# A change to a kernel

A Trainium2 kernel in raw Bass. Each change is traced through the code before it is run; then its result is given, and at the end why.

## The inputs

The reference program's inputs, by name, type and shape:

~~~text
x: float32 [16, 128, 128]
ctx_1024: float32 [16, 128, 128]
mask_BxS2_bf1: bool [16, 128]
L0_xattn_W_Q: float32 [128, 128]
L0_xattn_W_K: float32 [128, 128]
L0_xattn_W_V: float32 [128, 128]
L0_xattn_W_O: float32 [128, 128]
L0_ffn_rhs: float32 [128, 128]
L1_xattn_Wq: float32 [128, 128]
L1_xattn_bq: float32 [128]
L1_xattn_Wk: float32 [128, 128]
L1_xattn_bk: float32 [128]
L1_xattn_Wv: float32 [128, 128]
L1_xattn_bv: float32 [128]
L1_xattn_Wo: float32 [128, 128]
L1_xattn_bo: float32 [128]
L1_ffn_router_w: float32 [128, 8]
L1_ffn_w_gate: float32 [8, 128, 64]
L1_ffn_w_up: float32 [8, 128, 64]
L1_ffn_w_down: float32 [8, 64, 128]
L1_ffn_ws_gate: float32 [128, 128]
L1_ffn_ws_up: float32 [128, 128]
L1_ffn_ws_down: float32 [128, 128]
~~~

## The kernel

This version passes the check below. Parts that the changes do not touch are left out, as marked.

~~~python
from contextlib import ExitStack
import numpy as np
import concourse.bass as bass
from concourse import mybir
F32 = mybir.dt.float32
F32R = mybir.dt.float32r
BF16 = mybir.dt.bfloat16
U8 = mybir.dt.uint8
ALU = mybir.AluOpType
ACT = mybir.ActivationFunctionType
AX = mybir.AxisListType
B, S, D = 16, 128, 128
GB = 4
NG = B // GB
T = GB * S
H0, DH0 = 8, 16
H1, DH1 = 16, 8
NE, FE, FS = 8, 64, 128
NC = NE * FE // 128
NB = NC + 1
# ... lines 21 to 25 left out
PACK = [("ident", 128), ("wq0", 128), ("wk0", 128), ("wv01", 256), ("mask0", 4), ("mask1", 4),
        ("bq1", 1), ("bk1", 1), ("bv1", 1), ("wo0", 128), ("rhsT", 128), ("wq1", 128), ("wk1", 128), ("wo1", 128),
        ("bo1", 128), ("maskM", 4), ("tri", 64), ("rowM", GB * 4),
        ("router", 8), ("down", NB * 128),
        ("selW", NC * 128), ("gate", NB * 128), ("up", NB * 128)]
COL = {}
_at = 0
for _n, _w in PACK:
    COL[_n] = (_at, _at + _w)
    _at += _w
NPACK = _at
# ... lines 37 to 43 stand in the diff
    "C2": [f"max{u}" for u in range(2, 16, 4)] + [f"s{u}" for u in range(2, 16, 3)] + ["OT", "lgT", "U0", "U2", "U4"],
    "C3": [f"max{u}" for u in range(3, 16, 4)] + ["AV01", "O1p", "U1", "U3"],
    "D": ["MT", "AV23", "WtT", "W0", "W1", "W2", "W3"],
}
BANK_OF = {use: bank for bank, uses in BANK_USES.items() for use in uses}
def upto(g, use):
    uses = BANK_USES[BANK_OF[use]]
    return g * len(uses) + uses.index(use) + 1
def first_group(g):
    return isinstance(g, int) and g == 0
def wait(eng, sem, value):
    if not (isinstance(value, int) and value <= 0):
        eng.wait_ge(sem, value)
def build(nc, x_d, ctx_d, mask_d, pack_d, out_d):
    with ExitStack() as stack:
        def sb(name, shape, dt=F32):
            return stack.enter_context(nc.sbuf_tensor(name, shape, dt))
        def sem(name):
            return stack.enter_context(nc.semaphore(name))
# ... lines 63 to 66 left out
        down = const("down").rearrange("p (c d) -> p c d", c=NB)
# ... lines 68 to 71 left out
        guH = sb("guH", [128, 2, NB, 128], F32R)
        guL = sb("guL", [128, 2, NB, 128], F32R)
# ... lines 74 to 87 left out
        xin, ctx = sb("xin", [128, GB, D]), sb("ctx", [128, GB, D])
# ... lines 89 to 92 left out
        lnve, lnrs, lnnm = ([sb(f"{n}{i}", [128, GB]) for i in range(4)] for n in ("lnve", "lnrs", "lnnm"))
        lnx = [sb(f"lnx{i}", [128, GB, D]) for i in (0, 1, 3)]
        lnx.insert(2, lnx[0])
        lnT0, ctxT, cfT = (sb(n, [128, T]) for n in ("lnT0", "ctxT", "cfT"))
        lnT2 = lnT0
# ... lines 98 to 106 left out
        x1, x2, xb, x3, y3 = (sb(n, [128, GB, D]) for n in ("x1", "x2", "xb", "x3", "y3"))
# ... lines 108 to 122 left out
        raw_sel, raw_gu = raw[:, 0:NC * 128], raw[:, NC * 128:(NC + 2 * NB) * 128]
# ... lines 124 to 133 left out
        sg = [sb(f"sg{i}", [128, T]) for i in range(2)]
        hid = [sb(f"hid{i}", [128, T]) for i in range(2)]
        psA = stack.enter_context(nc.psum_tensor("psA", [128, 1024], F32))
        bank = {"A0": psA[:, 0:512], "A1": psA[:, 512:1024]}
        for n in ("C0", "C1", "C2", "C3", "D", "O"):
# ... lines 139 to 141 left out
            elif n != "C1":
                bank[n] = stack.enter_context(nc.psum_tensor("ps" + n, [128, 512], F32))[:, :]
        def scores0(g, b):
            return psC if first_group(g) and b % 2 else psA
        k_stack, q_stack = (nc.dram_tensor(n, (3 * D, T), F32).ap() for n in ("k_stack", "q_stack"))
        k_part, q_part = (a.rearrange("(p s) t -> s p t", s=3) for a in (k_stack, q_stack))
        full = {b: sem(f"full_{b}") for b in BANK_USES}
        drained = {b: sem(f"drained_{b}") for b in BANK_USES}
        s_pack = [sem(f"s_pack{i}") for i in range(4)]
        s_mask, s_x, s_ctx, s_mk, s_out = sem("s_mask"), sem("s_x"), sem("s_ctx"), sem("s_mk"), sem("s_out")
        zeroed = sem("zeroed")
# ... lines 153 to 162 stand in the diff
                                                                                  "qg1_dma", "ones1_ready"))
        k_written, q_written, ks1_dma = sem("k_written"), sem("q_written"), sem("ks1_dma")
        qs1_dma = [sem(f"qs1_dma{i}") for i in range(2)]
        rec1, av_even = sem("rec1"), sem("av_even")
        t3h_ready = sem("t3h_ready")
        tks = {n: sem("tk_" + n) for n in ("max", "exp", "sum", "rec", "p", "gt", "ge", "mix", "max2", "rank", "w")}
        wxh_ready = sem("wxh_ready")
        hid_ready, y_drained = sem("hid_ready"), sem("y_drained")
        down_done = sem("down_done")
# ... lines 172 to 182 left out
        def has_next(g):
            return not (isinstance(g, int) and g == NG - 1)
        @block.sync
        def _(sp):
            def load_x(g):
                if not first_group(g):
                    sp.wait_ge(drained["A0"], upto(g - 1, "O0p"))
                sp.dma_start(xin[:], x_d[bass.ts(g, GB)].rearrange("b t d -> t b d")).then_inc(s_x, 16)
            def load_ctx(g):
                if not first_group(g):
                    sp.wait_ge(full["A0"], upto(g - 1, "cfT"))
# ... lines 194 to 196 left out
            def keys_out(g):
# ... lines 198 to 200 left out
                sp.wait_ge(drained["A1"], upto(g, "K1"))
# ... lines 202 to 205 left out
            def queries_out(g):
# ... lines 207 to 212 left out
                sp.wait_ge(drained["A0"], upto(g, "Q1"))
                sp.dma_start(q_part[2], Ql1[:].bitcast(F32)).then_inc(q_written, 16)
            def queries_in(g, b):
                if b == 0:
                    sp.wait_ge(q_written, 48 * g + 48)
                if b >= 2:
                    use = f"s{4 * b - 5}"
                    sp.wait_ge(full[BANK_OF[use]], upto(g, use))
                src = q_stack.rearrange("(w j r) t -> j r w t", w=4, j=4)
                for j in range(4):
                    sp.dma_start(QS1[24 * j:24 * j + 24, b % 2, :, j].bitcast(F32),
                                 src[j][:, :, 128 * b:128 * b + 128]).then_inc(qs1_dma[b % 2], 16)
# ... lines 225 to 236 left out
            def stage_a(g):
                keys_out(g)
                if has_next(g):
                    load_ctx(g + 1)
                keys_in(g)
                if has_next(g):
                    load_x(g + 1)
                if first_group(g):
# ... lines 245 to 260 left out
        def _(pool):
# ... lines 262 to 267 left out
            def rstd(i, g):
                pool.wait_ge(ln[i]["var"], g + 1)
                p.tensor_tensor(lnrs[i][:], lnve[i][:], nhalf[:], ALU.pow).then_inc(ln[i]["rstd"], 1)
            def masks(g):
                pool.wait_ge(mk["row"], g + 1)
                wait(pool, mk["fill"], g * GB)
                p.tensor_tensor(omk[:], ones[:].unsqueeze(1).to_broadcast([128, GB, 128]), mrow[:], ALU.subtract)
                p.tensor_tensor(mdiag[:], mrow[:], ident.unsqueeze(1).to_broadcast([128, GB, 128]),
                                ALU.mult).then_inc(mk["diag"], 1)
            def headsum(g, b):
# ... lines 278 to 280 left out
                if b >= 2 or not first_group(g):
                    pool.wait_ge(hrec_ready, n - 1)
                p.tensor_tensor(hs[:, 0:4], e[:, 0:4], e[:, 4:8], ALU.add).then_inc(hs_step, 1)
                pool.wait_ge(hs_step, 2 * n + 1)
                p.tensor_tensor(hs[:, 4:6], hs[:, 0:2], hs[:, 2:4], ALU.add).then_inc(hs_step, 1)
                pool.wait_ge(hs_step, 2 * n + 2)
                p.tensor_tensor(hsum[b % 2][:], hs[:, 4], hs[:, 5], ALU.add).then_inc(hsum_ready, 1)
            def bias_residual(g):
                pool.wait_ge(x2_ready, g + 1)
                pool.wait_ge(cst["cb"], 1)
                if not first_group(g):
                    pool.wait_ge(drained["C3"], upto(g - 1, "O1p"))
                p.tensor_tensor(xb[:], x2[:], cb1[:].unsqueeze(1).to_broadcast([128, GB, D]), ALU.add).then_inc(xb_ready, 1)
            def stage_a(g):
                pool.wait_ge(zeroed, 1)
                p.memset(ones[:], 1.0).then_inc(cst["ones"], 1)
                rstd(0, g)
# ... lines 298 to 310 left out
                rstd(1, g)
                rstd(2, g)
                rstd(0, g + 1)
                bias_residual(g)
            def both(g):
# ... lines 316 to 318 left out
                rstd(3, g - 1)
                rstd(1, g)
                if has_next(g):
                    rstd(0, g + 1)
                rstd(2, g)
                bias_residual(g)
            def stage_c(m):
                rstd(3, m)
            skewed(pool, stage_a, both, stage_c)
        @block.scalar
        def _(act):
            a = nc.scalar
            def wfull(use, g):
                act.wait_ge(full[BANK_OF[use]], upto(g, use))
            def normalize(i, src, g):
                act.wait_ge(ln[i]["shift"], g + 1)
                if i == 0:
                    wait(act, full["A1"], prev(g, "lnT2"))
                elif i == 1:
# ... lines 338 to 344 stand in the diff
            def prev(g, use):
                return 0 if first_group(g) else upto(g - 1, use)
            def a1_ln(g):
                act.wait_ge(s_x, 16 * g + 16)
                normalize(0, xin, g)
            def a1_t(g):
                wfull("lnT0", g)
                a.copy(lnT0[:], bank["A0"]).then_inc(drained["A0"], 1)
                wfull("ctxT", g)
                a.copy(ctxT[:], bank["A1"]).then_inc(drained["A1"], 1)
            def a1_q(g):
                wfull("Q0", g)
                wait(act, biased0, GB * g)
                for j in range(4):
# ... lines 359 to 368 stand in the diff
                if b >= 2 or not first_group(g):
                    act.wait_ge(av0, n - 1)
                a.activation(E0[b % 2][:].rearrange("p h q -> p (h q)"), scores0(g, b)[:, :], ACT.Exp, scale=0.25).then_inc(exp0, 1)
            def a3_o0(g):
                act.wait_ge(av0, GB * g + GB)
                wait(act, full["A0"], prev(g, "O0p"))
                a.copy(O0T[:], bank["O"]).then_inc(o0_drained, 1)
            def a3_ctx(g):
                wfull("cfT", g)
                wait(act, full["A1"], prev(g, "K1"))
                a.copy(cfT[:], bank["A0"]).then_inc(drained["A0"], 1)
            def a3_k1(g):
                wfull("K1", g)
                wait(act, k_written, 48 * g)
                a.activation(Kh1[:], bank["A1"], ACT.Identity, bias=const("bk1")).then_inc(kh1_ready, 1)
# ... lines 384 to 387 left out
            def a3_v1(g):
                wfull("V1", g)
                act.wait_ge(mk["four"], g + 1)
                if first_group(g):
                    act.wait_ge(cst["vs"], 1)
                for b in range(GB):
                    dst = bass.AP(tensor=VS1[:].tensor, offset=b * H1 * 64,
                                  ap=[[GB * H1 * 64, 128], [4 * 64, 4], [72, 4], [1, DH1]])
                    src = bank["A0"][:, 128 * b:128 * b + 128].rearrange("p (w j d) -> p w j d", w=4, j=4)
                    ins = a.activation(dst, src, ACT.Copy, scale=mkeep4[:, b:b + 1])
                ins.then_inc(drained["A0"], 1)
            def a3_t2(g):
                wfull("lnT2", g)
                a.copy(lnT2[:], bank["A1"]).then_inc(drained["A1"], 1)
            def a3_q1(g):
                wfull("Q1", g)
                wait(act, q_written, 48 * g)
                wait(act, qg1_dma, 64 * g)
                a.activation(Qh1[:], bank["A0"], ACT.Identity, bias=const("bq1")).then_inc(qh1_ready, 1)
            def c1_exp(m, u):
                use = f"s{u}"
                wfull(use, m)
                if u == 8:
                    act.wait_ge(av_even, 2 * m + 1)
                elif u == 12:
                    act.wait_ge(full["C3"], upto(m, "AV01"))
                a.activation(E1[u // 4 % 2][:, u % 4].rearrange("p j q -> p (j q)"), bank[BANK_OF[use]], ACT.Exp,
                             scale=SCALE1).then_inc(drained[BANK_OF[use]], 1)
            def c1_out(m, half):
                use = ("AV01", "AV23")[half]
                wfull(use, m)
                a.copy(OU[:, 2 * half:2 * half + 2].rearrange("p b w q -> p (b w q)"),
                       bank[BANK_OF[use]]).then_inc(drained[BANK_OF[use]], 1)
            def c2_oT(m):
                wfull("OT", m)
                a.copy(O1T[:], bank["C2"]).then_inc(drained["C2"], 1)
            def c2_ln(m):
                normalize(3, x3, m)
            def c2_t(m):
                wfull("T3", m)
                a.copy(T3h[:], bank["C0"]).then_inc(t3h_ready, 1)
            def c2_router(m):
                wfull("lg", m)
                a.copy(lgs[0:NE, :], bank["C1"][0:NE, :]).then_inc(drained["C1"], 1)
            def c2_exp(m):
                act.wait_ge(drained["C2"], upto(m, "lgT"))
                a.activation(tke[:], tke[:], ACT.Exp).then_inc(tks["exp"], 1)
            def c2_w(m):
                wfull("WtT", m)
                a.copy(Wx[0:NE, :], bank["D"][0:NE, :]).then_inc(wxh_ready, 1)
            def c2_silu(m, i):
                wfull(f"G{i}", m)
                if i >= 2:
                    last = "U0" if i == 2 else f"W{i - 3}"
                    act.wait_ge(drained[BANK_OF[last]], upto(m, last))
                a.activation(sg[i % 2][:], bank[BANK_OF[f"G{i}"]], ACT.Silu).then_inc(drained[BANK_OF[f"G{i}"]], 1)
            act.wait_ge(s_pack[0], 16)
            a.copy(identr[:], ident).then_inc(cst["act"], 1)
            def late_constants():
# ... lines 447 to 449 left out
                a.copy(routerH[:], const("router"))
                a.copy(guH[:].rearrange("p k c f -> p (k c f)"), raw_gu)
                a.copy(rowM[:], const("rowM"))
                a.copy(selW[:].rearrange("p c k -> p (c k)"), raw_sel).then_inc(cst["whi"], 1)
            def stage_a(g):
                a1_ln(g)
                a1_t(g)
# ... lines 457 to 465 left out
                a3_k1(g)
                a3_v1(g)
                normalize(1, x1, g)
                a3_km(g)
                normalize(2, x2, g)
# ... lines 471 to 480 stand in the diff
                    for u in range(begin, end):
                        c1_exp(m, u)
                a2_exp(g, 0)
                a2_exp(g, 1)
                exps(0, 5)
# ... lines 486 to 495 left out
                a3_k1(g)
# ... lines 497 to 499 left out
                normalize(1, x1, g)
# ... lines 501 to 503 left out
                c2_silu(m, 0)
                c2_silu(m, 1)
                c2_w(m)
                normalize(2, x2, g)
                c2_silu(m, 2)
# ... lines 509 to 517 stand in the diff
                    if u == 11:
                        c1_out(m, 0)
                c1_out(m, 1)
                c2_oT(m)
                c2_ln(m)
                c2_t(m)
                c2_router(m)
                c2_exp(m)
                c2_silu(m, 0)
                c2_silu(m, 1)
                c2_w(m)
                for i in range(2, NB):
                    c2_silu(m, i)
            skewed(act, stage_a, both, stage_c)
        @block.vector
        def _(dve):
            v = nc.vector
            def wfull(use, g):
                dve.wait_ge(full[BANK_OF[use]], upto(g, use))
            def stats(i, src, g):
                for b in range(GB):
                    ins = v.bn_stats(lnst[i][:, b], src[:, b])
                ins.then_inc(ln[i]["stats"], 1)
                dve.wait_ge(ln[i]["stats"], g + 1)
                v.memset(pause[:], 0.0)
                for b in range(GB):
                    ins = v.bn_aggr(lnmv[i][:, b], lnst[i][:, b])
                ins.then_inc(ln[i]["mv"], 1)
                dve.wait_ge(ln[i]["mv"], g + 1)
                v.tensor_scalar(lnve[i][:], lnmv[i][:, :, 1], EPS, None, ALU.add).then_inc(ln[i]["var"], 1)
            def shift(i, g):
# ... lines 549 to 554 stand in the diff
                v.tensor_copy(mrow[:], mk8[:]).then_inc(mk["row"], 1)
            def a1_k(g):
                wfull("K0", g)
                wait(dve, biased0, GB * g)
                v.tensor_copy(Kg0[0:64, 0], bank["A1"][0:64])
                v.tensor_copy(Kg0[64:128, 1], bank["A1"][64:128]).then_inc(drained["A1"], 1)
            def a2_max(g, b):
                dve.wait_ge(scored0, GB * g + b + 1)
                if b > 0 or not first_group(g):
# ... lines 564 to 566 left out
            def a2_norm(g, b):
                n = GB * g + b
                dve.wait_ge(hsum_ready, n + 1)
                if b >= 2 or not first_group(g):
# ... lines 571 to 574 left out
                v.tensor_tensor(e[:], e[:], hrec[b % 2][:].unsqueeze(1).to_broadcast([128, H0, S]), ALU.mult).then_inc(attn0, 1)
            def a3_fill(g):
                if not first_group(g):
                    dve.wait_ge(drained["A0"], upto(g - 1, "V1"))
                    dve.wait_ge(full["A0"], upto(g - 1, "cfT"))
# ... lines 580 to 583 left out
                for b in range(GB):
                    v.scalar_tensor_tensor(out=fill[:, b], in0=omk[:, b], scalar=mfill4[:, b:b + 1], in1=mdiag[:, b],
                                           op0=ALU.mult, op1=ALU.add).then_inc(mk["fill"], 1)
            def a3_sums(g):
                if not first_group(g):
                    dve.wait_ge(full["D"], upto(g - 1, "AV23"))
                dst = bass.AP(tensor=VS1[:].tensor, offset=32, ap=[[GB * H1 * 64, 128], [H1 * 64, GB], [256, 4], [65, 4]])
                src = mkeep4[:].unsqueeze(2).unsqueeze(3).to_broadcast([128, GB, 4, 4])
                v.tensor_copy(dst, src).then_inc(ones1_ready, 1)
            def a3_k1(g):
                dve.wait_ge(kh1_ready, g + 1)
                wait(dve, k_written, 48 * g)
                v.scalar_tensor_tensor(out=Kl1[:], in0=bank["A1"], scalar=const("bk1"), in1=Kh1[:].bitcast(F32),
                                       op0=ALU.add, op1=ALU.subtract).then_inc(drained["A1"], 1)
            def a3_x1(g):
                wfull("O0p", g)
                v.tensor_tensor(x1[:], bank3("A0"), xin[:], ALU.add).then_inc(drained["A0"], 1)
            def a3_stats1(g):
                dve.wait_ge(drained["A0"], upto(g, "O0p"))
# ... lines 603 to 608 stand in the diff
                dve.wait_ge(q_scale, g + 1)
                v.reciprocal(lrec[:], lscale[:]).then_inc(q_rec, 1)
                dve.wait_ge(q_rec, g + 1)
                for b in range(GB):
                    ins = v.tensor_scalar(qz[:, b], lnx[1][:, b], lrec[:, b:b + 1], MAGIC, ALU.mult, ALU.add)
                ins.then_inc(q_int, 1)
            def a3_qT(g):
                wfull("qT", g)
                v.tensor_scalar(qT[:], bank["A1"], -MAGIC, None, ALU.add).then_inc(drained["A1"], 1)
            def a3_x2(g):
                wfull("qmm", g)
                for b in range(GB):
                    ins = v.scalar_tensor_tensor(out=qres[:, b], in0=bank3("A0")[:, b], scalar=lscale[:, b:b + 1],
                                                 in1=rscale[:], op0=ALU.mult, op1=ALU.mult)
                ins.then_inc(drained["A0"], 1)
# ... lines 624 to 629 stand in the diff
                dve.wait_ge(qh1_ready, g + 1)
                wait(dve, q_written, 48 * g)
                v.scalar_tensor_tensor(out=Ql1[:], in0=bank["A0"], scalar=const("bq1"), in1=Qh1[:].bitcast(F32),
                                       op0=ALU.add, op1=ALU.subtract).then_inc(drained["A0"], 1)
            def b_max(m, u):
                use = f"max{u}"
                wfull(use, m)
                v.tensor_reduce(negM1[:, 4 * u:4 * u + 4], bank[BANK_OF[use]].rearrange("p (j k) -> p j k", j=4), AX.X,
                                ALU.max, negate=True).then_inc(drained[BANK_OF[use]], 1)
            def b_mx(m):
                wfull("MT", m)
                src = bank["D"][0:64, 0:128].unsqueeze(1).to_broadcast([64, 4, 128])
                v.tensor_tensor(MX[0:64], src, maskM[0:64].unsqueeze(2).to_broadcast([64, 4, 128]),
                                ALU.mult).then_inc(drained["D"], 1)
            def c2_rec(m):
                for half in range(2):
                    use = f"TO{half}"
                    wfull(use, m)
                    ps = bank[BANK_OF[use]].rearrange("p (n c) -> p n c", n=8)
# ... lines 649 to 651 left out
                    v.tensor_tensor(out, ps[:, :, 0:32].rearrange("p n (j d) -> p n j d", j=4),
                                    Rq[:, half].unsqueeze(3).to_broadcast([128, 8, 4, DH1]),
                                    ALU.mult).then_inc(drained[BANK_OF[use]], 1)
            def c2_x3(m):
                wfull("O1p", m)
                dve.wait_ge(xb_ready, m + 1)
                v.tensor_tensor(x3[:], bank3("C3"), xb[:], ALU.add).then_inc(drained["C3"], 1)
                dve.wait_ge(drained["C3"], upto(m, "O1p"))
                stats(3, x3, m)
# ... lines 661 to 663 left out
            def c2_soft(m):
                wfull("lgT", m)
# ... lines 666 to 668 left out
                v.tensor_tensor(tke[:], lg, tk["nmax"][:].unsqueeze(2).to_broadcast([128, GB, NE]), ALU.add)\
                    .then_inc(drained["C2"], 1)
            def c2_topk(m):
                dve.wait_ge(tks["exp"], m + 1)
                v.tensor_reduce(tk["sum"][:], tke[:], AX.X, ALU.add).then_inc(tks["sum"], 1)
# ... lines 674 to 676 left out
                v.tensor_tensor(tkp[:], tke[:], tk["rec"][:].unsqueeze(2).to_broadcast([128, GB, NE]), ALU.mult)\
# ... lines 678 to 683 left out
            def c2_keep(m):
                dve.wait_ge(tks["ge"], m + 1)
                tri = const("tri").rearrange("p (i j) -> p i j", i=NE).unsqueeze(1).to_broadcast([128, GB, NE, NE])
                v.tensor_tensor(gmix[:], ge[:], tri, ALU.mult).then_inc(tks["mix"], 1)
# ... lines 688 to 690 left out
                v.tensor_reduce(rank[:], gt[:], AX.X, ALU.add).then_inc(tks["rank"], 1)
                dve.wait_ge(tks["rank"], m + 1)
                v.scalar_tensor_tensor(out=Wt[:], in0=rank[:], scalar=TOPK - 0.5, in1=tkp[:], op0=ALU.is_lt,
                                       op1=ALU.mult).then_inc(tks["w"], 1)
            def c2_w(m):
                dve.wait_ge(wxh_ready, m + 1)
# ... lines 697 to 710 stand in the diff
                    dve.wait_ge(down_done, n - 1)
                v.tensor_tensor(hid[i % 2][:], sg[i % 2][:], bank["D"], ALU.mult).then_inc(drained["D"], 1)
            def c2_out(m):
                dve.wait_ge(down_done, NB * m + NB)
                dve.wait_ge(s_out, 16 * m + 1)
                v.tensor_tensor(y3[:], bank3("O"), x3[:], ALU.add).then_inc(y_drained, 1)
            def setup():
# ... lines 718 to 727 left out
                v.tensor_tensor(mkeep[:], mcol[:], mtmp[:, 2], ALU.add).then_inc(cst["masks"], 1)
                dve.wait_ge(cst["mtmp"], 3)
                v.tensor_tensor(mfill[:], mcol[:], mtmp[:, 1], ALU.mult).then_inc(cst["masks"], 1)
                dve.wait_ge(cst["masks"], 2)
            def setup2():
# ... lines 733 to 735 left out
                v.tensor_scalar(rtmp[:, 1:2], rtmp[:, 0:1], 1e-12, INV127, ALU.max, ALU.mult).then_inc(cst["rq"], 1)
# ... lines 737 to 739 left out
                v.tensor_scalar(rq[:, 0], const("rhsT"), rtmp[:, 2:3], MAGIC, ALU.mult, ALU.add).then_inc(cst["rq"], 1)
# ... lines 741 to 743 left out
            def setup2_end():
                dve.wait_ge(cst["psR"], 1)
                v.tensor_scalar(rhsq[:], bank["C2"][:, 0:128], -MAGIC, None, ALU.add)
                v.tensor_copy(rscale[:], bank["C2"][:, 128:256])
                v.tensor_tensor(cb1[:], bank["C2"][:, 256:384], const("bo1"), ALU.add).then_inc(cst["cb"], 1)
# ... lines 749 to 754 left out
                                guH[:].rearrange("p k c f -> p (k c f)").bitcast(F32), ALU.subtract).then_inc(cst["wlo"], 1)
            def a1_stats(g):
                dve.wait_ge(s_x, 16 * g + 16)
                stats(0, xin, g)
            def stage_a(g):
# ... lines 760 to 766 stand in the diff
                a1_k(g)
                a3_fill(g)
                dve.wait_ge(cst["vs"], 1)
                a3_sums(g)
                a2_max(g, 0)
# ... lines 772 to 774 left out
                setup2_end()
                for b in range(2, GB):
                    a2_max(g, b)
                    a2_norm(g, b - 1)
                a2_norm(g, GB - 1)
# ... lines 780 to 793 stand in the diff
                m = g - 1
                a1_mask(g)
                def maxima(begin, end):
                    for u in range(begin, end):
                        b_max(m, u)
# ... lines 799 to 808 left out
                a2_norm(g, 1)
                a2_max(g, 3)
                a2_norm(g, 2)
                a2_norm(g, GB - 1)
                c2_rec(m)
# ... lines 814 to 824 stand in the diff
                c2_soft(m)
# ... lines 826 to 842 stand in the diff
                    b_max(m, u)
# ... lines 844 to 850 stand in the diff
                c2_keep(m)
                c2_hidden(m, 0)
# ... lines 853 to 858 stand in the diff
        def _(pe):
            t = nc.tensor
            def claim(use, g):
                bk = BANK_OF[use]
                if bk in ("A0", "A1") or BANK_USES[bk].index(use) > 0:
                    wait(pe, drained[bk], upto(g, use) - 1)
                return bank[bk]
            def done(ins, use):
                ins.then_inc(full[BANK_OF[use]], 1)
            def wdrained(use, g):
                pe.wait_ge(drained[BANK_OF[use]], upto(g, use))
            def turn(use, src, g):
                ps = claim(use, g)
                for b in range(GB):
                    ins = t.transpose(ps[:, 128 * b:128 * b + 128], src[:, b], ident)
                done(ins, use)
            def project(use, w, xT, g):
                ps = claim(use, g)
# ... lines 877 to 882 stand in the diff
            def a1_p(g):
                wdrained("lnT0", g)
                project("Q0", const("wq0"), lnT0[:], g)
# ... lines 886 to 900 stand in the diff
                elif b > 1:
                    pe.wait_ge(exp0, n - 1)
                else:
                    pe.wait_ge(cst["mtmp"], 2)
                cols = slice(128 * b, 128 * b + 128)
# ... lines 906 to 908 left out
            def a2_bias(g, b):
                n = GB * g + b
                pe.wait_ge(m0_ready, n + 1)
                mv = negM0[:].unsqueeze(1).to_broadcast([128, 4, S])
                for k in range(2):
                    ins = t.matmul(scores0(g, b)[:, 512 * k:512 * k + 512], identr[:], mv, start=False, stop=True,
                                   skip_group_check=True)
                ins.then_inc(biased0, 1)
            def a2_av(g, b):
# ... lines 918 to 924 stand in the diff
                        ins = t.matmul(bank["O"][32 * p:32 * p + 32, cols], Vm0[:, b, 2 * p + j, :], E0[b % 2][:, 2 * p + j, :],
                                       start=(j == 0), stop=(j == 1), tile_position=(0, 32 * p))
                ins.then_inc(av0, 1)
            def a3_ctx(g):
                pe.wait_ge(mk["fill"], GB * g + GB)
                pe.wait_ge(exp0, GB * g + GB)
                ps = claim("cfT", g)
                for b in range(GB):
                    ins = t.matmul(ps[:, 128 * b:128 * b + 128], ctx[:, b], fill[:, b], start=True, stop=True)
                done(ins, "cfT")
            def a3_k1(g):
                wdrained("cfT", g)
                project("K1", const("wk1"), cfT[:], g)
            def a3_v1(g):
                ps = claim("V1", g)
# ... lines 940 to 942 left out
                done(ins, "V1")
            def a3_o0(g):
                pe.wait_ge(o0_drained, g + 1)
                ps = claim("O0p", g)
# ... lines 947 to 949 left out
                done(ins, "O0p")
# ... lines 951 to 953 left out
            def a3_qmm(g):
                wdrained("qT", g)
                ps = claim("qmm", g)
                for b in range(GB):
                    ins = t.matmul(ps[:, 128 * b:128 * b + 128], qT[:, 128 * b:128 * b + 128], rhsq[:], start=True, stop=True)
# ... lines 959 to 964 stand in the diff
                project("Q1", const("wq1"), lnT2[:], g)
            def b_scores(m, u):
                b, G = divmod(u, 4)
                cols = slice(128 * b, 128 * b + 128)
                if u == 0:
                    pe.wait_ge(qg1_dma, 64 * m + 64)
                    pe.wait_ge(km1_ready, 4 * m + 4)
                ps = claim(f"max{u}", m)
                done(t.matmul(ps, Qg1[:, G, cols], Km1[:, :, cols], start=True, stop=True), f"max{u}")
            def b_turn(m):
                for u in (12, 13, 14, 15):
                    wdrained(f"max{u}", m)
                ps = claim("MT", m)
                done(t.transpose(ps[:, 0:128], negM1[:], ident), "MT")
            def c1_scores(m, u):
# ... lines 980 to 986 left out
                ps = claim(f"s{u}", m)
                t.matmul(ps, KS1[:, G, cols], QS1[:, b % 2, G].rearrange("r j q -> r (j q)"), start=True, stop=False)
                done(t.matmul(ps, rowM[:, u:u + 1].to_broadcast([128, 128]), MX[:].rearrange("p j q -> p (j q)"), start=False, stop=True), f"s{u}")
            def c1_av(m, b):
# ... lines 991 to 993 left out
                if b == 0:
                    pe.wait_ge(ones1_ready, m + 1)
                    wdrained("V1", m)
                if b % 2 == 0:
                    claim(use, m)
                for w in range(2):
                    cols = slice(256 * (b % 2) + 128 * w, 256 * (b % 2) + 128 * w + 128)
                    for j in range(4):
                        for k in range(2):
                            G = 2 * w + k
                            ins = t.matmul(bank[BANK_OF[use]][64 * k:64 * k + 64, cols], VS1[:, b, 4 * G + j, :],
                                           E1[b % 2][:, G, j, :], start=(j == 0), stop=(j == 3), tile_position=(0, 64 * k))
                if b % 2:
                    done(ins, use)
                else:
                    ins.then_inc(av_even, 1)
            def c2_back(m, half):
                wdrained(("AV01", "AV23")[half], m)
                use = f"TO{half}"
                ps = claim(use, m)
                for n in range(4):
                    ins = t.transpose(ps[:, 128 * n:128 * n + 128], OU[:, 2 * half + n // 2, n % 2], ident)
                done(ins, use)
# ... lines 1017 to 1020 left out
            def c2_o(m):
                wdrained("OT", m)
                ps = claim("O1p", m)
                for b in range(GB):
                    ins = t.matmul(ps[:, 128 * b:128 * b + 128], O1T[:, 128 * b:128 * b + 128], const("wo1"),
                                   start=True, stop=True)
# ... lines 1027 to 1032 stand in the diff
                t.matmul(ps, wl, T3h[:], start=False, stop=False)
                return t.matmul(ps, wh, T3l[:], start=False, stop=True)
            def c2_router(m):
                wdrained("T3", m)
                ps = claim("lg", m)
                done(split_product(ps[0:NE, :], routerH[:], routerL[:]), "lg")
            def c2_lgT(m):
                wdrained("lg", m)
                ps = claim("lgT", m)
                for b in range(GB):
                    ins = t.transpose(ps[:, 128 * b:128 * b + 128], lgs[:, 128 * b:128 * b + 128], ident)
                done(ins, "lgT")
            def c2_wT(m):
                pe.wait_ge(tks["w"], m + 1)
                ps = claim("WtT", m)
                for b in range(GB):
                    ins = t.transpose(ps[0:NE, 128 * b:128 * b + 128], Wt[:, b], ident)
                done(ins, "WtT")
            def c2_gate(m, i):
                use = f"G{i}"
                done(split_product(claim(use, m), guH[:, 0, (i - 1) % NB], guL[:, 0, (i - 1) % NB]), use)
            def c2_up(m, i):
                use = f"U{i}"
                done(split_product(claim(use, m), guH[:, 1, (i - 1) % NB], guL[:, 1, (i - 1) % NB]), use)
            def c2_w(m, i):
                if i == 1:
                    wdrained("WtT", m)
                ps = claim(f"W{i - 1}", m)
                done(t.matmul(ps, selW[:, i - 1], Wx[:], start=True, stop=True), f"W{i - 1}")
            def c2_down(m, i):
                c = (i - 1) % NB
                if i == 0:
                    wdrained("U0", m)
                    pe.wait_ge(o0_drained, min(m + 2, NG) if isinstance(m, int) else m + 2)
                else:
                    wdrained(f"W{i - 1}", m)
                for b in range(GB):
                    ins = t.matmul(bank["O"][:, 128 * b:128 * b + 128], hid[i % 2][:, 128 * b:128 * b + 128], down[:, c, :],
                                   start=(i == 0 and b == 0), stop=(i == NB - 1), skip_group_check=True)
                ins.then_inc(down_done, 1)
# ... lines 1073 to 1084 left out
            def stage_a(g):
                setup()
                a1(g)
# ... lines 1088 to 1100 left out
                a2_av(g, GB - 1)
                pe.wait_ge(s_pack[1], 16)
                a3_o0(g)
                a3_k1(g)
                a3_v1(g)
                a3_qT(g)
# ... lines 1107 to 1112 stand in the diff
                if i + 1 < NB:
                    c2_gate(m, i + 1)
                    c2_up(m, i + 1)
                c2_down(m, i)
            def both(g):
                m = g - 1
                def maxima(begin, end):
                    for u in range(begin, end):
                        b_scores(m, u)
# ... lines 1122 to 1128 stand in the diff
                a1_v(g)
                maxima(8, 10)
                a2_scores(g, 0)
                maxima(10, 14)
                a2_bias(g, 0)
# ... lines 1134 to 1151 left out
                a2_av(g, 2)
                scores(12, 16)
                c1_av(m, 2)
                c2_back(m, 0)
                c1_av(m, GB - 1)
# ... lines 1157 to 1166 stand in the diff
                c2_gate(m, 0)
                c2_lgT(m)
                a3_qT(g)
                c2_gate(m, 1)
                c2_up(m, 0)
                a3_qmm(g)
                c2_up(m, 1)
                c2_wT(m)
                c2_down(m, 0)
                c2_blocks(m, 1)
                a3_t2(g)
# ... lines 1178 to 1184 stand in the diff
                b_turn(m)
                for b in range(GB):
                    for u in range(4):
                        c1_scores(m, 4 * b + u)
                    if b > 0:
# ... lines 1190 to 1203 left out
                c2_down(m, 0)
                for i in range(1, NB):
                    c2_blocks(m, i)
            skewed(pe, stage_a, both, stage_c)
_INS = ["x", "ctx", "mask", "pack"]
def kernel(x, ctx_1024, mask_BxS2_bf1, L0_xattn_W_Q, L0_xattn_W_K, L0_xattn_W_V, L0_xattn_W_O, L0_ffn_rhs,
# ... lines 1210 to 1217 left out
    def experts_out(w, ws):
        return np.concatenate([arr(w).reshape(NC, 128, D), arr(ws)[None]], axis=0).transpose(1, 0, 2).reshape(128, NB * D)
# ... lines 1220 to 1223 left out
    parts = {
# ... lines 1225 to 1227 left out
        "mask0": (p[:, None] // DH0 % 4 == j4).astype(f), "mask1": (p[:, None] // DH1 % 4 == j4).astype(f),
# ... lines 1229 to 1241 left out
    arrays = {
# ... lines 1243 to 1245 left out
        "pack": np.ascontiguousarray(np.concatenate([parts[n] for n, _ in PACK], axis=1)),
    }
    nc = bacc.Bacc("TRN2", target_bir_lowering=False, num_devices=1)
    ins = [nc.dram_tensor("in_" + n, arrays[n].shape, mybir.dt.from_np(arrays[n].dtype), kind="ExternalInput").ap() for n in _INS]
# ... lines 1250 to 1253 left out
~~~

## The check

Each version is built for the chip and then run in the instruction-level simulator with its race detector on. The run must end, and the outputs must be finite and agree with the reference within bounds. A version can fail by a data race, a semaphore race, a deadlock, NaN or inf, wrong values, a read of memory that it has not written, or a refusal by the build. The simulator fills memory that was never written with NaN and refuses most reads of bytes that still belong to an earlier tile.

## Change 1, to the kernel above

~~~diff
--- before.py
+++ after.py
@@ -37,7 +37,7 @@
 KEPT = COL["selW"][0]
 SPLITS = [COL["wo0"][0], COL["router"][0], KEPT]
 BANK_USES = {
-    "A0": ["lnT0", "Q0", "V0", "cfT", "O0p", "V1", "qmm", "Q1"],
+    "A0": ["lnT0", "Q0", "cfT", "O0p", "V1", "qmm", "Q1"],
     "A1": ["ctxT", "K0", "K1", "qT", "lnT2"],
     "C0": [f"max{u}" for u in range(0, 16, 4)] + [f"s{u}" for u in range(0, 16, 3)] + ["TO0", "T3", "G0", "G2", "G4"],
     "C1": [f"max{u}" for u in range(1, 16, 4)] + [f"s{u}" for u in range(1, 16, 3)] + ["TO1", "lg", "G1", "G3"],
@@ -153,10 +153,10 @@
         cst = {n: sem("c_" + n) for n in ("ones", "act", "dve", "mf", "psT", "mcol", "psN", "mtmp", "masks", "rq",
                                           "psR", "cb", "wlo", "whi", "vs")}
         mk = {n: sem("mk_" + n) for n in ("row", "diag", "four", "fill")}
-        ln = [{n: sem(f"ln{i}_{n}") for n in ("stats", "mv", "var", "rstd", "shift", "out")} for i in range(4)]
+        ln = [{n: sem(f"ln{i}_{n}") for n in ("stats", "mv", "var", "rstd", "shift", "out", "out2")} for i in range(4)]
         scored0, m0_ready, biased0, exp0 = sem("scored0"), sem("m0_ready"), sem("biased0"), sem("exp0")
         hs_step, hsum_ready, hrec_ready, attn0, av0 = (sem(n) for n in ("hs_step", "hsum_ready", "hrec_ready", "attn0", "av0"))
-        o0_drained = sem("o0_drained")
+        o0_drained, v0_full, v0_drained = sem("o0_drained"), sem("v0_full"), sem("v0_drained")
         q_amax, q_scale, q_rec, q_int, q_res = (sem(n) for n in ("q_amax", "q_scale", "q_rec", "q_int", "q_res"))
         x2_ready, xb_ready = sem("x2_ready"), sem("xb_ready")
         kh1_ready, km1_ready, qh1_ready, qg1_dma, ones1_ready = (sem(n) for n in ("kh1_ready", "kl1_ready", "qh1_ready",
@@ -338,7 +338,7 @@
                     wait(act, q_int, g)
                 elif i == 2:
                     act.wait_ge(full["A0"], upto(g, "lnT0"))
-                for b in range(GB):
+                for b in range(GB // 2):
                     ins = a.activation(lnx[i][:, b], src[:, b], ACT.Identity, bias=lnnm[i][:, b:b + 1],
                                        scale=lnrs[i][:, b:b + 1])
                 ins.then_inc(ln[i]["out"], 1)
@@ -359,10 +359,10 @@
                     ins = a.activation(Qm0[:, j], bank["A0"], ACT.Copy, scale=mask0[:, j:j + 1])
                 ins.then_inc(drained["A0"], 1)
             def a1_v(g):
-                wfull("V0", g)
+                act.wait_ge(v0_full, g + 1)
                 wait(act, av0, GB * g)
                 dst = bass.AP(tensor=Vm0[:].tensor, offset=0, ap=[[GB * H0 * 32, 128], [64, GB * 4], [48, 2], [1, DH0]])
-                a.copy(dst, bank["A0"].rearrange("p (n j d) -> p n j d", j=2, d=DH0)).then_inc(drained["A0"], 1)
+                a.copy(dst, bank["O"].rearrange("p (n j d) -> p n j d", j=2, d=DH0)).then_inc(v0_drained, 1)
             def a2_exp(g, b):
                 n = GB * g + b
                 act.wait_ge(biased0, n + 1)
@@ -471,10 +471,10 @@
                 a3_t2(g)
                 a3_q1(g)
                 a1_ln(g + 1)
+                a1_t(g + 1)
                 act.wait_ge(zeroed, 9)
             def both(g):
                 m = g - 1
-                a1_t(g)
                 a1_q(g)
                 a1_v(g)
                 def exps(begin, end):
@@ -509,9 +509,10 @@
                 a3_t2(g)
                 c2_silu(m, 3)
                 a3_q1(g)
+                c2_silu(m, 4)
                 if has_next(g):
                     a1_ln(g + 1)
-                c2_silu(m, 4)
+                    a1_t(g + 1)
             def stage_c(m):
                 for u in range(16):
                     c1_exp(m, u)
@@ -549,6 +550,16 @@
                 dve.wait_ge(ln[i]["rstd"], g + 1)
                 v.scalar_tensor_tensor(out=lnnm[i][:], in0=lnmv[i][:, :, 0], scalar=-1.0, in1=lnrs[i][:],
                                        op0=ALU.mult, op1=ALU.mult).then_inc(ln[i]["shift"], 1)
+            def normalize(i, src, g):
+                shift(i, g)
+                dve.wait_ge(ln[i]["shift"], g + 1)
+                if i == 0 and not first_group(g):
+                    dve.wait_ge(full["A1"], upto(g - 1, "lnT2"))
+                elif i == 2:
+                    dve.wait_ge(full["A0"], upto(g, "lnT0"))
+                for b in range(GB // 2, GB):
+                    ins = v.tensor_scalar(lnx[i][:, b], src[:, b], lnrs[i][:, b:b + 1], lnnm[i][:, b:b + 1], ALU.mult, ALU.add)
+                ins.then_inc(ln[i]["out2"], 1)
             def a1_mask(g):
                 dve.wait_ge(s_mk, 16 * g + 16)
                 wait(dve, mk["diag"], g)
@@ -603,6 +614,7 @@
                 stats(1, x1, g)
             def a3_quant(g):
                 dve.wait_ge(ln[1]["out"], g + 1)
+                dve.wait_ge(ln[1]["out2"], g + 1)
                 v.tensor_reduce(amax[:], lnx[1][:], AX.X, ALU.max, apply_absolute_value=True).then_inc(q_amax, 1)
                 dve.wait_ge(q_amax, g + 1)
                 v.tensor_scalar(lscale[:], amax[:], 1e-12, INV127, ALU.max, ALU.mult).then_inc(q_scale, 1)
@@ -624,6 +636,7 @@
                 dve.wait_ge(drained["A0"], upto(g, "qmm"))
                 wait(dve, xb_ready, g)
                 v.tensor_tensor(x2[:], x1[:], qres[:], ALU.add).then_inc(x2_ready, 1)
+            def a3_stats2(g):
                 dve.wait_ge(x2_ready, g + 1)
                 stats(2, x2, g)
             def a3_q1(g):
@@ -697,14 +710,15 @@
                 v.tensor_tensor(Wx[32:32 + NE, :], bank["D"][0:NE, :], Wx[0:NE, :].bitcast(F32),
                                 ALU.subtract).then_inc(drained["D"], 1)
             def c2_hidden(m, i):
-                n = NB * m + i
                 bG, bU = BANK_OF[f"G{i}"], BANK_OF[f"U{i}"]
                 dve.wait_ge(drained[bG], upto(m, f"G{i}"))
                 wfull(f"U{i}", m)
                 if i == 0:
                     v.tensor_tensor(hid[0][:], sg[0][:], bank[bU], ALU.mult).then_inc(drained[bU], 1)
-                    return
-                v.tensor_tensor(sg[i % 2][:], sg[i % 2][:], bank[bU], ALU.mult).then_inc(drained[bU], 1)
+                else:
+                    v.tensor_tensor(sg[i % 2][:], sg[i % 2][:], bank[bU], ALU.mult).then_inc(drained[bU], 1)
+            def c2_weigh(m, i):
+                n, bU = NB * m + i, BANK_OF[f"U{i}"]
                 wfull(f"W{i - 1}", m)
                 dve.wait_ge(drained[bU], upto(m, f"U{i}"))
                 if i >= 2:
@@ -760,7 +774,7 @@
                 a1_stats(g)
                 dve.wait_ge(s_pack[0], 16)
                 setup()
-                shift(0, g)
+                normalize(0, xin, g)
                 a1_mask(g)
                 v.memset(VS1[:], 0.0).then_inc(cst["vs"], 1)
                 dve.wait_ge(zeroed, 2)
@@ -780,14 +794,15 @@
                 a3_x1(g)
                 a3_stats1(g)
                 a3_k1(g)
-                shift(1, g)
+                normalize(1, x1, g)
                 setup3()
                 a3_quant(g)
                 a3_qT(g)
                 a3_x2(g)
+                a3_stats2(g)
                 a1_stats(g + 1)
-                shift(2, g)
-                shift(0, g + 1)
+                normalize(2, x2, g)
+                normalize(0, xin, g + 1)
                 a3_q1(g)
                 dve.wait_ge(zeroed, 9)
             def both(g):
@@ -814,11 +829,11 @@
                 a3_x1(g)
                 c2_x3(m)
                 a3_k1(g)
-                shift(3, m)
+                normalize(3, x3, m)
                 a3_stats1(g)
                 a3_sums(g)
                 c2_t(m)
-                shift(1, g)
+                normalize(1, x1, g)
                 if has_next(g):
                     a1_stats(g + 1)
                 a3_quant(g)
@@ -826,17 +841,22 @@
                 a3_qT(g)
                 c2_topk(m)
                 c2_keep(m)
+                c2_hidden(m, 0)
                 a3_x2(g)
-                c2_hidden(m, 0)
+                c2_hidden(m, 1)
                 c2_w(m)
-                shift(2, g)
-                if has_next(g):
-                    shift(0, g + 1)
-                c2_hidden(m, 1)
+                a3_stats2(g)
+                c2_weigh(m, 1)
+                normalize(2, x2, g)
                 c2_hidden(m, 2)
+                c2_weigh(m, 2)
                 c2_hidden(m, 3)
+                c2_weigh(m, 3)
                 a3_q1(g)
                 c2_hidden(m, 4)
+                c2_weigh(m, 4)
+                if has_next(g):
+                    normalize(0, xin, g + 1)
                 c2_out(m)
             def stage_c(m):
                 for u in range(16):
@@ -844,7 +864,7 @@
                 b_mx(m)
                 c2_rec(m)
                 c2_x3(m)
-                shift(3, m)
+                normalize(3, x3, m)
                 c2_t(m)
                 c2_soft(m)
                 c2_topk(m)
@@ -853,6 +873,7 @@
                 c2_w(m)
                 for i in range(1, NB):
                     c2_hidden(m, i)
+                    c2_weigh(m, i)
                 c2_out(m)
             skewed(dve, stage_a, both, stage_c)
         @block.tensor
@@ -877,6 +898,7 @@
                 done(t.matmul(ps, w, xT, start=True, stop=True), use)
             def a1(g):
                 pe.wait_ge(ln[0]["out"], g + 1)
+                pe.wait_ge(ln[0]["out2"], g + 1)
                 turn("lnT0", lnx[0], g)
                 pe.wait_ge(s_ctx, 16 * g + 16)
                 turn("ctxT", ctx, g)
@@ -886,15 +908,15 @@
                 wdrained("ctxT", g)
                 project("K0", const("wk0"), ctxT[:], g)
             def a1_v(g):
-                ps = claim("V0", g)
+                ps = bank["O"]
                 for b in range(GB):
                     ins = t.matmul(ps[:, 128 * b:128 * b + 128], ctxT[:, 128 * b:128 * b + 128], const("wv01")[:, 0:128],
                                    start=True, stop=True)
-                done(ins, "V0")
+                ins.then_inc(v0_full, 1)
             def a2_scores(g, b):
                 n = GB * g + b
                 if b == 0:
-                    pe.wait_ge(drained["A0"], upto(g, "V0"))
+                    pe.wait_ge(drained["A0"], upto(g, "Q0"))
                     pe.wait_ge(drained["A1"], upto(g, "K0"))
                 elif not first_group(g):
                     pe.wait_ge(exp0, n)
@@ -918,7 +940,7 @@
                 n = GB * g + b
                 pe.wait_ge(attn0, n + 1)
                 if b == 0:
-                    wait(pe, o0_drained, g)
+                    pe.wait_ge(v0_drained, g + 1)
                 cols = slice(128 * b, 128 * b + 128)
                 for j in range(2):
                     for p in range(4):
@@ -959,6 +981,7 @@
                 done(ins, "qmm")
             def a3_t2(g):
                 pe.wait_ge(ln[2]["out"], g + 1)
+                pe.wait_ge(ln[2]["out2"], g + 1)
                 turn("lnT2", lnx[2], g)
             def a3_q1(g):
                 wdrained("lnT2", g)
@@ -1027,6 +1050,7 @@
                 done(ins, "O1p")
             def c2_t(m):
                 pe.wait_ge(ln[3]["out"], m + 1)
+                pe.wait_ge(ln[3]["out2"], m + 1)
                 turn("T3", lnx[3], m)
             def split_product(ps, wh, wl):
                 t.matmul(ps, wh, T3h[:], start=True, stop=False)
@@ -1107,6 +1131,7 @@
                 a3_qmm(g)
                 a3_t2(g)
                 a3_q1(g)
+                a1(g + 1)
                 pe.wait_ge(cst["wlo"], 1)
             def c2_blocks(m, i):
                 c2_w(m, i)
@@ -1122,7 +1147,6 @@
                 def scores(begin, end):
                     for u in range(begin, end):
                         c1_scores(m, u)
-                a1(g)
                 maxima(0, 4)
                 a1_p(g)
                 maxima(4, 8)
@@ -1157,10 +1181,10 @@
                 a3_ctx(g)
                 c2_back(m, 1)
                 a2_av(g, GB - 1)
-                a3_k1(g)
                 c2_oT(m)
                 a3_o0(g)
                 c2_o(m)
+                a3_k1(g)
                 a3_v1(g)
                 c2_t(m)
                 c2_router(m)
@@ -1178,7 +1202,10 @@
                 c2_blocks(m, 2)
                 a3_q1(g)
                 c2_blocks(m, 3)
-                c2_blocks(m, 4)
+                c2_w(m, 4)
+                if has_next(g):
+                    a1(g + 1)
+                c2_down(m, 4)
             def stage_c(m):
                 for u in range(16):
                     b_scores(m, u)
~~~

### Trace

1. Hunks in order.
- `BANK_USES["A0"]` drops "V0": 7 uses a group. Bank A1 keeps 5.
- New semaphores `out2` (four), `v0_full`, `v0_drained`.
- ACT `normalize` covers b = 0, 1. ACT `a1_v` reads bank O, increments `v0_drained`.
- ACT `a1_t(g + 1)` moves to the end of the previous stage; `c2_silu(m, 4)` goes before `a1_ln(g + 1)`.
- DVE gains `normalize` for b = 2, 3 (writes `lnx`, increments `out2`); `a3_quant` waits on both; `a3_stats2` splits off; `c2_hidden` splits into hidden and `c2_weigh`; DVE order changes.
- PE: `a1`, `a3_t2`, `c2_t` wait `out2`; `a1_v` writes bank O; `a2_scores` waits "Q0"; `a2_av` waits `v0_drained`; `a1(g + 1)` moves earlier; `a3_k1` moves after `c2_o`; the last block is split around `a1(g + 1)`.

2. Do the A0 counts still agree? Fulls: lnT0, Q0, cfT, O0p, V1, qmm, Q1, all by PE. Drains: lnT0, Q0, cfT, V1 by ACT; O0p, qmm, Q1 by DVE. Seven each. ACT `a1_v` increments only `v0_drained`. For g=0 `cfT` claims drained 2; for g=1, 9. `a3_ctx` also waits `exp0` at GB*g+GB, so scores in psA have been read. No printed line names "V0" any longer.

3. Is bank O free when `a1_v(g)` writes it without a claim? For g=0 the printed code has no earlier O user; PE setup lines are left out. For g=1 the earlier user is `a2_av(0, ...)`, read by ACT's O0T copy; PE passed `pe.wait_ge(o0_drained, g + 1)` in `a3_o0(0)`. For g=2 the last users are `c2_down(0, 0..4)` and the DVE read in `c2_out(0)`. PE runs `maxima(4, 8)` before `a1_v(2)`; `claim("max4", 1)` waits for C0's drain by `b_max(1, 0)`, which DVE issues after `c2_out(0)` on a strict FIFO engine. That wait orders the read before the V0 write. g=3 is the same with `c2_out(1)`.

4. After V0, `a2_av(g, 0)` waits `v0_drained` g+1, which covers both Vm0 and the bank read. The removed `o0_drained` g wait is implied by `a3_o0(g-1)` on PE. V0 uses start=True, and each AV quadrant starts again with `start=(j == 0)`, so no V0 sum remains. ACT's Vm0 overwrite keeps `wait(act, av0, GB * g)`. `c2_down(m, 0)` waits `o0_drained` m+2 = g+1.

5. `a1(g + 1)` at the end of group g. `lnT0` claims drained A0 at 7(g+1), which is Q1(g), incremented by DVE `a3_q1(g)`. `ctxT` claims A1 at 5(g+1), which is lnT2(g). ACT then overwrites SBUF `lnT0`, which is also `lnT2`; its reader project Q1(g) is complete because Q1 was drained before the transpose. SBUF `ctxT` is read by K0(g), V0(g) and V1(g), all earlier matmuls on PE, and ACT waits full A1 for the new ctxT. Both overwrites are ordered.

6. The shared `lnx[0]`/`lnx[2]`. DVE normalize(2, g) waits full A0 "lnT0" of g; normalize(0, g+1) waits full A1 "lnT2" of g. ACT has the same two waits. PE turns wait for both `out` and `out2`. `lnx[1]`: readers are on DVE, which passed full qT(g-1), behind `q_int` on PE, and ACT keeps `q_int`. `lnx[3]` for m: DVE passed full O1p(m), behind T3(m-1) on PE. All four halves are guarded.

7. DVE operands: `lnrs` and `lnnm` are fp32 [128,1] pointers of one dtype; src and out are SBUF fp32. `lnnm` is a same-engine read after write, closed by `dve.wait_ge(ln[i]["shift"], g + 1)`; `lnrs` was waited for in `shift`. x1, x2, x3 and xin have waits after their writers. Pool's next `rstd` follows a `var` that DVE issues after its own normalize, so `lnrs` is not overwritten early. The mult-add may round differently from ACT's single fma, by about an ulp.

8. Pool order in both: rstd 3, 1, 0(g+1), 2. DVE stats order: `c2_x3`, stats1, `a1_stats(g + 1)`, `a3_stats2`. They match, and normalize(2) comes after all of them. In stage_a Pool wants 1, 2, 0; DVE does stats1, stats2, stats0, then normalizes. No circular wait.

9. The expert blocks, middle group. PE: up0, qmm, up1, wT, down0, W0, G2, U2, down1, t2, W1, G3, U3, down2, Q1, W2, G4, U4, down3, W3, a1(g+1), down4. DVE: hidden0, x2, hidden1, c2_w, stats2, weigh1, normalize2, hidden2, weigh2, hidden3, weigh3, q1, hidden4, weigh4, normalize0, out.
- hidden1 needs G1 drained and U1 full, both before wT is needed.
- weigh1 needs W0, which needs WtT drained by DVE `c2_w`, earlier.
- `a3_t2` needs normalize2 on both engines. ACT reaches it after `c2_w(m)`. It closes.
- weigh2 waits W1 and down_done 5m+1 (down0); weigh3 waits W2 and 5m+2. hid slots 0 and 1 are free then.
- DVE q1 needs ACT's Qh1, which follows silu3; silu3 needs G3 and drained W0.
- a1(g+1) needs weigh4, which needs W3, issued before a1, and down_done 5m+3, issued too. ACT silu4 needs G4 and drained W1 and precedes `a1_ln`. down4 then follows; c2_out waits 5m+5.
ACT silu3 overwrites sg[1] only after W0's drain, silu4 overwrites sg[0] only after W1's. The split keeps `dve.wait_ge(drained[bU], ...)` before sg is reread.

10. Group ends. In stage_a, DVE normalize(0, 1) waits lnT2(0), which needs DVE normalize(2, 0), earlier, then q1 runs. PE a1(1) waits Q1 drained. In both(3), `has_next` is false on all three engines, so neither a1 nor a1_t is issued. stage_c calls hidden then weigh for each i, as the old body did; i=0 has no weigh, as the old return did.

11. `a3_k1` after `c2_o` on PE: can ACT block? PE `c2_o` needs ACT `c2_oT`; ACT `a3_k1` needs K1. A cycle exists if ACT issues `c2_oT` after `a3_k1`. ACT lines 486–495 are left out. ACT `c2_ln` and `c2_t` must lie between k1 and `normalize(1)`, since DVE does `a3_k1`, normalize 3, `c2_t`, then normalize 1. The three hidden lines 497–499 would hold these two and `a3_v1`; lines 501–503 suit km, router and exp. `c2_oT` therefore most likely precedes `a3_k1`. DVE already had `c2_x3` before `a3_k1`, which matches the new PE order.

12. `s_ctx` for g+1 is now needed before down4, hence before y of m. The SP body of both is left out. Its load_x(g+1) must already precede that output, because DVE stats(g+1) precede `c2_out`; in stage_a load_ctx precedes load_x. A store of y(m) before load_ctx would deadlock, but nothing printed suggests it. load_ctx itself waits full cfT(g), much earlier.

13. Weighing. No printed line yields a race or a count error. What remains is a deadlock in unseen ACT or SP order, or unseen setup use of bank O. The riskiest new access is V0's unclaimed write to bank O against `c2_out`'s read, closed by `claim("max4", m)` waiting on `b_max(m, 0)`. The forecast is a pass.

Verdict before the run: it passes the check (chance of passing: 85 in 100).

### Result

The version passed the check.

## Why change 1 passed

A near version deadlocked:

~~~text
DeadlockException: Deadlock detected!
simulate(): machine quiescent with 5 timeline(s) still parked — deadlock:
  Core 0: ACT waits for DVE, DVE waits for ACT.
  The program has branches, so an instruction said to be still to come may never run.
  Core 0: ACT is stuck at I-715 (RegisterAlu, just before kernel.py:342): ln2_shift (Sem161) is 1 and must be >= 2. DVE I-1495 (TensorScalarPtr, kernel.py:551) would add 1, but comes 2 instructions after I-1491, where DVE is stuck; 1 more instruction would add to it.
[cut]
~~~

From that version to this one:

~~~diff
--- before.py
+++ after.py
@@ -848,8 +848,6 @@
                 a3_stats2(g)
                 c2_weigh(m, 1)
+                normalize(2, x2, g)
                 c2_hidden(m, 2)
-                normalize(2, x2, g)
-                if has_next(g):
-                    normalize(0, xin, g + 1)
                 c2_weigh(m, 2)
                 c2_hidden(m, 3)
@@ -858,4 +856,6 @@
                 c2_hidden(m, 4)
                 c2_weigh(m, 4)
+                if has_next(g):
+                    normalize(0, xin, g + 1)
                 c2_out(m)
             def stage_c(m):
~~~

The easiest place to break is the DVE order in `both`, because `normalize` on DVE now also holds `shift(i, g)`, and ACT's `normalize` opens with `act.wait_ge(ln[i]["shift"], g + 1)`.

ACT runs `c2_silu(m, 0)`, `c2_silu(m, 1)`, `c2_w(m)`, `normalize(2, x2, g)` and then `c2_silu(m, 2)`. Only that last call drains G2, and DVE's `c2_hidden(m, 2)` waits for it with `dve.wait_ge(drained[bG], upto(m, f"G{i}"))`. So DVE must issue the ln2 shift before `c2_hidden(m, 2)`. The line `normalize(2, x2, g)`, placed just before it, does this. What DVE needs earlier, G0 and G1 drained and `wxh_ready`, ACT provides before its own `normalize(2, x2, g)`.

The near version had `c2_hidden(m, 2)` first. Its message shows ACT with ln2_shift at 1 and needing 2, which is g = 1. I-1495 at the `shift` instruction would add the 1, but it lies behind I-1491, where DVE is stuck. The cut message does not print DVE's wait; it is likely the G2 drain in `c2_hidden(0, 2)`. The cycle rule comes from the code's waits and each engine's program order; the message confirms that ACT and DVE wait for each other.

On a chip. No chip run of this version is shown, and a pass in the simulator leaves that open.

The trace in hindsight. The forecast was right. Step 9 came nearest: it listed the passing DVE order and noted that ACT reaches `normalize2` "after `c2_w(m)`". It never stated the deciding pair, that G2 is drained only after ACT's `normalize(2, x2, g)`, so that DVE's shift must precede `c2_hidden(m, 2)`. Step 13 ranked the V0 write to bank O as riskiest instead.

Step 8 is inexact on `stage_a`: it says DVE does the three stats and "then normalizes", but `normalize(1, x1, g)` stands before `a3_stats2(g)`. Pool's order 1, 2, 0 still matches, so its conclusion holds. 

Steps 11 and 12 rested on left-out ACT and SP lines and guessed their order; step 3 left unseen PE setup lines open. The pass settles, for the simulator, that neither order deadlocks and that setup use of bank O raises no race.

To carry over. When an instruction that another engine waits for is moved or merged into a larger helper, list both engines' orders side by side and check that it is issued before any wait on something the other engine produces only afterwards.
